# A change to a kernel

A Trainium2 kernel in raw Bass. Each change is traced through the code before it is run; then its result is given, and at the end why.

## The inputs

From the reference program:

~~~python
kernel_name = 'mk_macaron_d2_jaxref_r8_d0eea1'
~~~

The reference program's inputs, by name, type and shape:

~~~text
L0_attn_hidden_states: float32 [16, 512, 128]
L0_attn_Wq: float32 [128, 128]
L0_attn_bq: float32 [128]
L0_attn_Wk: float32 [128, 128]
L0_attn_bk: float32 [128]
L0_attn_Wv: float32 [128, 128]
L0_attn_bv: float32 [128]
L0_attn_Wo: float32 [128, 128]
L0_attn_bo: float32 [128]
L0_attn_ln_w: float32 [128]
L0_attn_ln_b: float32 [128]
L0_ffn_W: float32 [128, 128]
L0_ffn_b: float32 [128]
L0_ffn_V_r: float32 [128, 32]
L0_ffn_C: float32 [128, 32]
L1_attn_Wq: float32 [128, 128]
L1_attn_bq: float32 [128]
L1_attn_Wk: float32 [128, 128]
L1_attn_bk: float32 [128]
L1_attn_Wv: float32 [128, 128]
L1_attn_bv: float32 [128]
L1_attn_Wo: float32 [128, 128]
L1_attn_bo: float32 [128]
L1_attn_src_blocks: int32 [3]
L1_attn_tgt_blocks: int32 [3]
L1_ffn_gate_w: float32 [8, 128]
L1_ffn_w1: float32 [8, 128, 128]
L1_ffn_w2: float32 [8, 128, 128]
L1_ffn_w3: float32 [8, 128, 128]
L1_ffn_w1s: float32 [1, 128, 128]
L1_ffn_w2s: float32 [1, 128, 128]
L1_ffn_w3s: float32 [1, 128, 128]
~~~

## The kernel

This version passes the check below. Parts that the changes do not touch are left out, as marked.

~~~python
from contextlib import ExitStack
import numpy as np
import concourse.bass as bass
from concourse import mybir
F32 = mybir.dt.float32
F32R = mybir.dt.float32r
I32 = mybir.dt.int32
U32 = mybir.dt.uint32
ALU = mybir.AluOpType
ACT = mybir.ActivationFunctionType
AX_X = mybir.AxisListType.X
P = 128
NB = 16
S = 512
TC = S // P
NH = 16
HD = P // NH
NG = 4
ROWS = 32
NE = 8
EX = NE + 1
HALF = S // 2
MASK_BLOCK = 64
NJ = S // MASK_BLOCK
TOKENS_OF_BLOCK = MASK_BLOCK // NH
EPS = 1e-5
RSQRT_GUESS = float(0x5F3759DF)
ADD0 = 3 * HD
VW = HD + 1
NX = 5
QUADS = 3
B_ST = 0
B_SM = 2
B_UT = 4
B_SIDE, SIDES = 5, 3
WIN = 8
TURN = 12 * WIN
SM_AT = (0, 1, 2, 3, 5, 6, 8, 9)
JOB = 10
UNIT = 1.75
S1_AT = (0, 8, 24, 40)
S2_AT = (48, 64, 80, 88)
S2_MAX_AT = (31, 42, 63, 73)
L1_AT = (16, 32, 56, 72)
L1_MAX_AT = (0, 10, 21, 52)
SIDE_EVENTS = frozenset("ffn_xt ffn_y p0_xt p0_qkv p0_op turn state rows o_t o_y m_xt m_logits m_gt m_gu m_down "
                        "p1_xt p1_qkv p1_op".split())
HOP = 0.8
LAG = {
    "act": {n: HOP for n in "st ffn_xt p0_xt p1_xt o_t m_xt p0_op p1_op state m_gt m_gu".split()},
    "dve": {**{n: HOP for n in "sm ffn_y p0_qkv p1_qkv turn rows o_y m_logits m_down m_probs".split()},
            "m_gu": 2 * HOP},
    "pool": {**{n: HOP for n in "ffn_stats p0_stats p1_stats m_stats p0_sums p0_hi p1_hi m_index".split()},
             "turn": 2 * HOP},
    "sp": {"m_gt": 2 * HOP, "p1_values": HOP},
    "pe": {},
}
class Timeline:
    def __init__(self):
        self.marks = []
    def at(self, pos, name, *args):
        self.marks.append((pos, len(self.marks), name, args))
    def close(self):
        self.no, self.use, count, numbered = {}, {}, {}, []
        ends, uses, moved = [-1e9] * SIDES, [0] * SIDES, {}
        marks = sorted(self.marks, key=lambda m: m[:2], reverse=True)
        def put_back(mark):
            at = len(marks)
            while at and marks[at - 1][:2] < mark[:2]:
                at -= 1
            marks.insert(at, mark)
        while marks:
            pos, i, name, args = marks.pop()
            key = (name,) + args
            if name in SIDE_EVENTS:
                half = moved.get(key[:-1]) if name == "m_down" and args[-1] else None
                if half is not None:
                    bank, first = half
                    if pos < first + 0.7:
                        put_back((first + 0.7, i, name, args))
                        continue
                else:
                    bank = min(range(SIDES), key=lambda k: ends[k])
                    if pos < ends[bank] + 0.15:
                        put_back((ends[bank] + 0.15, i, name, args))
                        continue
                    self.use[key] = bank, uses[bank]
                    uses[bank] += 1
                    if name == "m_down":
                        moved[key[:-1]] = bank, pos
                ends[bank] = pos + (1e6 if name == "m_down" and half is None else 0) + \
                    max(LAG[e].get(name, 0) for e in ("act", "dve"))
            n = count[name] = count.get(name, -1) + 1
            self.no[key] = n
            numbered.append((pos, i, name, args, n))
        self.order = {e: sorted(numbered, key=lambda m: (m[0] + lag.get(m[2], 0), m[1])) for e, lag in LAG.items()}
        return self
def window(t, start, kind, b, g):
    for i in range(WIN):
        t.at(start + i, "st", kind, b, g, i)
    for kc in range(TC):
        t.at(start + 2 * kc + 3.3, "pv", kind, b, g, kc)
    t.at(start + 10.2, "uts", kind, b, g)
    t.at(start + 11.2, "turn", kind, b, g)
    if kind == "S1":
        t.at(start + 14.2, "state", b, g)
def max_job(t, start, kind, b, g):
    seen = [0, 0]
    for slot in SM_AT:
        half = (start + slot + 1) % 2
        t.at(start + slot + 0.01, "sm", kind, b, g, half, seen[half])
        seen[half] += 1
    t.at(start + JOB + 0.6, "mx", kind, b, g)
    t.at(start + JOB + 1.2, "rows", kind, b, g)
def ffn_events(t, start, b, k):
    t.at(start, "ffn_stats", b, k)
    t.at(start + 1.4, "ffn_xt", b, k)
    t.at(start + 2.4, "ffn_bias", b, k)
    t.at(start + 4.2, "ffn_y", b, k)
def moe_events(t, start, units, b, k):
    t.at(start, "m_stats", b, k)
    t.at(start + 1.4, "m_xt", b, k)
    t.at(start + 3.8, "m_logits", b, k)
    t.at(start + 5.2, "m_probs", b, k)
    t.at(start + 7, "m_index", b, k)
    t.at(start + 9.2, "m_gt", b, k)
    for e in range(EX):
        t.at(units + 2 * UNIT * e - 2, "m_xe", b, k, e)
        for h in range(2):
            t.at(units + UNIT * (2 * e + h) + 0.5, "m_gu", b, k, e, h)
    for tc in range(TC):
        for part in range(2):
            t.at(units + 2 * UNIT * EX + 1.4 + 2 * tc + part, "m_down", b, k, tc, part)
def moe_length():
    return 2 * UNIT * EX + 10
def timeline():
    t = Timeline()
    for b in range(NB):
        t0 = b * TURN
        t.at(t0 - 60, "load", b)
        ffn_events(t, t0 - 37, b, 0)
        p = t0 - 30.5
        t.at(p, "p0_stats", b)
        t.at(p + 1.4, "p0_xt", b)
        t.at(p + 4, "p0_res", b)
        for tc in range(TC):
            t.at(p + 4.6 + tc, "p0_qkv", b, tc)
        t.at(p + 9.4, "p0_squares", b)
        t.at(p + 11.5, "p0_sums", b)
        for i in range(2):
            t.at(p + 17 + i, "p0_hi", b, i)
        for g, at in enumerate((-11, -9, -5, 2)):
            for i in range(2):
                t.at(t0 + at + i + 0.4, "p0_op", b, g, i)
        for g in range(NG):
            window(t, t0 + S1_AT[g], "S1", b, g)
            window(t, t0 + S2_AT[g], "S2", b, g)
            max_job(t, t0 + S2_MAX_AT[g], "S2", b, g)
            window(t, t0 + 2 * TURN + L1_AT[g], "L1", b, g)
            max_job(t, t0 + 2 * TURN + L1_MAX_AT[g], "L1", b, g)
        o = t0 + TURN + 5
        t.at(o + 0.4, "o_t", b, 0)
        t.at(o + 1.9, "o_y", b, 0)
        ffn_events(t, o + 3.2, b, 1)
        moe_events(t, o + 8.5, t0 + TURN + 30, b, 0)
        p = t0 + TURN + 72
        t.at(p, "p1_stats", b)
        t.at(p + 1.4, "p1_xt", b)
        t.at(p + 2.4, "p1_res", b)
        for tc in range(TC):
            t.at(p + 4.2 + tc, "p1_qkv", b, tc)
        t.at(p + 8, "p1_values", b)
        for i in range(2):
            t.at(p + 8.2 + i, "p1_hi", b, i)
            for n in range(TC):
                t.at(p + 11.4 + 4 * i + n, "p1_op", b, n, i)
        o = t0 + 2 * TURN + 85
        t.at(o + 0.4, "o_t", b, 1)
        t.at(o + 1.9, "o_y", b, 1)
        if b < NB - 2:
            units = t0 + 3 * TURN + 72
            moe_events(t, t0 + 3 * TURN + 54, units, b, 1)
        else:
            units = o + (17 if b == NB - 1 else 27)
            moe_events(t, o + 3.2, units, b, 1)
        t.at(units + moe_length(), "store", b)
    return t.close()
def signals(nc, ctx, names):
    return {n: ctx.enter_context(nc.semaphore(n)) for n in names.split()}
def build(nc, x, ffn_wT, ffn_vT, ffn_cT, ffn_b, wqkv0, bqkv0, wo0, bo0, lnw, lnb,
          wqkv1, bqkv1, wo1, bo1, src, tgt, gateT, w13, w2, ident, consts, out):
    line = timeline()
    order, no, use = line.order, line.no, line.use
    with ExitStack() as ctx:
        def sb(name, shape, dt=F32):
            return ctx.enter_context(nc.sbuf_tensor(name, shape, dt))
        ps = ctx.enter_context(nc.psum_tensor("ps", [P, 8, 512], F32))
        gates_dram = [nc.dram_tensor(f"gates_dram{i}", [EX * S], F32).ap() for i in range(2)]
        id_sb = sb("id_sb", [P, P])
        con = sb("con", [P, 25])
        weff = sb("weff", [P, P])
        wqkv = [sb(f"wqkv_{i}", [P, 3 * P]) for i in range(2)]
        bqkv = [sb(f"bqkv_{i}", [P, 3 * P]) for i in range(2)]
        wo = [sb(f"wo_{i}", [P, P]) for i in range(2)]
        bo = [sb(f"bo_{i}", [P, P]) for i in range(2)]
        bffn = sb("bffn", [P, P])
        gate_w = sb("gate_w", [P, NE])
        w13_sb = sb("w13_sb", [P, EX, 2, P])
        w2_sb = sb("w2_sb", [P, EX, P])
        maskb = sb("maskb", [P, NJ])
        X = [sb(f"X{i}", [P, TC, P]) for i in range(NX)]
        xT_a = sb("xT_a", [P, S])
        xT_b = sb("xT_b", [P, S])
        xT_m = [sb(f"xT_m{i}", [P, S]) for i in range(2)]
        O = [sb(f"O{i}", [P, TC, P]) for i in range(2)]
        OT = xT_b
        stack0 = [sb(f"stack0{n}", [P, TC * NH, ROWS]) for n in "kq"]
        stack1 = [sb(f"stack1{n}", [P, NH * TC, ROWS]) for n in "kq"]
        qstack = sb("qstack", [P, TC * NG, ROWS])
        kT = [sb(f"kT{i}", [P, NG * S], F32R) for i in range(2)]
        qT = [sb(f"qT{i}", [P, NG * S], F32R) for i in range(2)]
        v_sb = [[sb(f"v{a}_{i}", [P, TC * NH * VW + ROWS - VW]) for i in range(2)] for a in range(2)]
        v_tok = sb("v_tok", [P, NH, TC, VW])
        qk = [sb(f"qk{i}", [P, TC, 2 * P]) for i in range(2)]
        probs = sb("probs", [P, QUADS, NG, S])
# ... lines 226 to 236 left out
        G = sb("G", [P, EX * S])
        gT = sb("gT", [EX, S])
        xe = [sb(f"xe{i}", [P, S]) for i in range(2)]
        th = [sb(f"th{i}", [P, HALF]) for i in range(2)]
        hid = sb("hid", [P, EX, S])
        lg = sb("lg", [P, TC, NE])
        lmax = sb("lmax", [P, TC])
# ... lines 244 to 248 left out
        pick = [sb(f"pick{i}", [P, TC, NE]) for i in range(2)]
        gate = sb("gate", [P, TC, EX])
        loaded = ctx.enter_context(nc.semaphore("loaded"))
        zeroed = ctx.enter_context(nc.semaphore("zeroed"))
        prep = ctx.enter_context(nc.semaphore("prep"))
        weff_psum = ctx.enter_context(nc.semaphore("weff_psum"))
        folded = ctx.enter_context(nc.semaphore("folded"))
# ... lines 256 to 262 left out
        hit = pr[:, 0:3, :]
        w13_flat = w13_sb[:].rearrange("p e k d -> p (e k d)")
        loads = [
            (id_sb[:], ident), (con[:], consts), (weff[:], ffn_wT), (vT, ffn_vT), (cT, ffn_cT),
            (wqkv[0][:], wqkv0), (wqkv[1][:], wqkv1), (wo[0][:], wo0), (wo[1][:], wo1),
            (lnw_sb, lnw), (lnb_sb, lnb), (gate_w[:], gateT), (w13_flat, w13), (w2_sb[:], w2),
# ... lines 269 to 273 left out
        with nc.Block() as setup:
            @setup.sync
            def _(sp):
                for dst, source in loads:
                    sp.dma_start(dst, source).then_inc(loaded, 16)
                sp.wait_ge(loaded, 16 * len(loads))
            @setup.gpsimd
            def _(pool):
                zero = [stack0[0][:], stack0[1][:], qstack[:], mx[:], v_tok[:],
                        v_sb[0][0][:], v_sb[0][1][:], v_sb[1][0][:], v_sb[1][1][:]]
                for t in zero:
                    nc.gpsimd.memset(t, 0.0).then_inc(zeroed, 1)
                pool.wait_ge(zeroed, len(zero))
                ones = [stack0[0][:, :, ADD0:ADD0 + 1], v_tok[:, :, :, HD:HD + 1]]
                ones += [v[:, 0:TC * NH * VW].rearrange("p (x e) -> p x e", e=VW)[:, :, HD:HD + 1] for v in v_sb[0]]
                for t in ones:
                    nc.gpsimd.memset(t, 1.0).then_inc(zeroed, 1)
            @setup.tensor
            def _(pe):
                pe.wait_ge(loaded, 16 * len(loads))
                nc.tensor.matmul(ps[:, 0, 0:P], vT, cT, start=True, stop=True).then_inc(weff_psum, 1)
                pe.wait_ge(prep, 5)
                nc.tensor.matmul(ps[:, 1, 0:P], cmat, weff[:], start=True, stop=True)
                nc.tensor.matmul(ps[:, 1, P:P + NE], cmat, gate_w[:], start=True, stop=True)
                nc.tensor.matmul(ps[:, 1, HALF:S], cmat, w13_flat[:, 4 * S:4 * S + HALF], start=True, stop=True)
                nc.tensor.matmul(ps[:, 2, 0:3 * P], cmat, scaled, start=True, stop=True)
                nc.tensor.matmul(ps[:, 3, 0:3 * P], lnb_sb.to_broadcast([P, P]), wqkv[0][:], start=True, stop=True)
                nc.tensor.matmul(ps[:, 0, 0:3 * P], cmat, wqkv[1][:], start=True, stop=True)
                for i in range(4):
                    ins = nc.tensor.matmul(ps[:, 4 + i, :], cmat, w13_flat[:, i * S:(i + 1) * S], start=True, stop=True)
                ins.then_inc(folded, 1)
            @setup.vector
            def _(dve):
                n = [0]
                def link(ins):
                    n[0] += 1
                    ins.then_inc(prep, 1)
                    dve.wait_ge(prep, n[0])
                scale = float(HD) ** -0.5
                dve.wait_ge(loaded, 16 * len(loads))
                link(nc.vector.tensor_scalar(cmat, id_sb[:], -1.0 / P, None, ALU.add))
                link(nc.vector.tensor_scalar(scaled, wqkv[0][:], lnw_sb, None, ALU.mult))
                link(nc.vector.tensor_scalar(wqkv[1][:, 0:P], wqkv[1][:, 0:P], scale, None, ALU.mult))
# ... lines 317 to 323 left out
                for r in range(3):
# ... lines 325 to 328 left out
                    link(nc.vector.tensor_scalar(hit[:, r, :], hit[:, r, :], pairs_f[:, 0, r:r + 1], None, ALU.mult))
                    link(nc.vector.tensor_tensor(maskb[:], con[:, 0:NJ] if r == 0 else maskb[:], hit[:, r, :],
                                                 ALU.max))
                link(nc.vector.tensor_scalar(maskb[:], maskb[:], -1.0, 1e9, ALU.add, ALU.mult))
                for tile, row in zip(stack1, (con[:, NJ:2 * NJ], maskb[:])):
# ... lines 334 to 341 left out
                for i in range(4):
                    link(nc.vector.tensor_copy(w13_flat[:, i * S:(i + 1) * S], ps[:, 4 + i, :]))
                link(nc.vector.tensor_copy(w13_flat[:, 4 * S:4 * S + HALF], ps[:, 1, HALF:S]))
        x_loaded = [ctx.enter_context(nc.semaphore(f"x_loaded{i}")) for i in range(2)]
        stored = [ctx.enter_context(nc.semaphore(f"stored{i}")) for i in range(2)]
        side_full = [ctx.enter_context(nc.semaphore(f"side_full{i}")) for i in range(SIDES)]
        side_read = [ctx.enter_context(nc.semaphore(f"side_read{i}")) for i in range(SIDES)]
        gates_in = [ctx.enter_context(nc.semaphore(f"gates_in{i}")) for i in range(3)]
        sem = signals(nc, ctx, "dve_step pool_step "
# ... lines 351 to 354 left out
                               "p1_var p1_r p1_res p1_hi p1_lo v_moved "
                               "m_var m_r m_shifted m_exped m_indexed m_gated gates_out m_xe m_tanh")
        o_part = (sem["o0_part"], sem["o1_part"])
        x_dram = x.rearrange("b (c p) d -> b p c d", p=P)
        out_dram = out.rearrange("b (c p) d -> b p c d", p=P)
        def side_bank(key):
            return ps[:, B_SIDE + use[key][0], :]
        def filled(key):
            return side_full[use[key][0]], use[key][1] + 1
        def read(key):
            return side_read[use[key][0]], use[key][1] + 1
        def full_signal(key):
            return side_full[use[key][0]]
        def read_signal(key):
            return side_read[use[key][0]]
        def tok(b):
            return X[b % NX]
        def window_no(kind, b, g):
            return no[("uts", kind, b, g)]
        def job_no(kind, b, g):
            return no[("mx", kind, b, g)]
        def run_no(b, k):
            return no[("m_stats", b, k)]
        def layer(kind):
            return 1 if kind == "L1" else 0
        def values_of(kind, b):
            return v_sb[layer(kind)][b % 2]
        def x_ready(b, k):
            if k == 0:
                return x_loaded[b % 2], 16 * (b // 2 + 1)
            return sem["o_added"], no[("o_y", b, 0)] + 1
        def moe_x_ready(b, k):
            if k == 0:
                return sem["ffn_done"], no[("ffn_y", b, 1)] + 1
            return sem["o_added"], no[("o_y", b, 1)] + 1
        gu_of = {no[key]: key for key in use if key[0] == "m_gu"}
        def play(engine, steps):
            for _, _, name, args, n in order[engine]:
                if name in steps:
                    steps[name](n, *args)
        block = ctx.enter_context(nc.Block())
        @block.sync
        def _(sp):
            def load(n, b):
                if b >= NX:
                    sp.wait_ge(stored[(b - NX) % 2], 16 * ((b - NX) // 2 + 1))
                sp.dma_start(tok(b)[:], x_dram[b]).then_inc(x_loaded[b % 2], 16)
            def m_gt(n, b, k):
                sp.wait_ge(*read(("m_gt", b, k)))
                sp.dma_start(gates_dram[n % 2].rearrange("(e s) -> e s", e=EX), gT[:]).then_inc(sem["gates_out"], 16)
                sp.wait_ge(sem["gates_out"], 16 * (n + 1))
                if n:
                    sp.wait_ge(sem["m_xe"], EX * n)
                for c in range(3):
                    cols = slice(c * 3 * S, (c + 1) * 3 * S)
                    sp.dma_start(G[:, cols], gates_dram[n % 2][cols].partition_broadcast(P)).then_inc(gates_in[c], 16)
            def p1_values(n, b):
                sp.wait_ge(*read(("p1_qkv", b, TC - 1)))
                v = v_sb[1][b % 2][:, 0:TC * NH * VW].rearrange("p (k g x) -> p k g x", k=TC, g=NG)
                source = v_tok[:].rearrange("p (k q) c e -> p k q (c e)", q=NG)
                for g in range(NG):
                    for q in range(NG):
                        sp.dma_start(v[ROWS * q:ROWS * (q + 1), :, g, :],
                                     source[ROWS * g:ROWS * (g + 1), :, q, :]).then_inc(sem["v_moved"], 16)
            def store(n, b):
                sp.wait_ge(*read(("m_down", b, 1, TC - 1, 0)))
                sp.dma_start(out_dram[b], tok(b)[:]).then_inc(stored[b % 2], 16)
            play("sp", dict(load=load, m_gt=m_gt, p1_values=p1_values, store=store))
            for i in range(2):
                sp.wait_ge(stored[i], 16 * (NB // 2))
        @block.tensor
        def _(pe):
            def take_side(key):
                if use[key][1]:
                    pe.wait_ge(side_read[use[key][0]], use[key][1])
                return side_bank(key)
            def turn_chunks(key, blocks):
                bank = take_side(key)
                for i, t in enumerate(blocks):
                    ins = nc.tensor.transpose(bank[:, i * P:(i + 1) * P], t, id_sb[:])
                ins.then_inc(full_signal(key), 1)
            def project(key, xT, weight, width):
                bank = take_side(key)
                for tc in range(TC):
                    ins = nc.tensor.matmul(bank[:, tc * width:(tc + 1) * width], xT[:, tc * P:(tc + 1) * P], weight,
                                           start=True, stop=True)
                ins.then_inc(full_signal(key), 1)
            def token_chunks(b):
                return [tok(b)[:, tc, :] for tc in range(TC)]
            def ffn_xt(n, b, k):
                pe.wait_ge(*x_ready(b, k))
                turn_chunks(("ffn_xt", b, k), token_chunks(b))
            def ffn_y(n, b, k):
                pe.wait_ge(*read(("ffn_xt", b, k)))
                project(("ffn_y", b, k), xT_a, weff[:], P)
            def p0_xt(n, b):
                pe.wait_ge(sem["ffn_done"], no[("ffn_y", b, 0)] + 1)
                turn_chunks(("p0_xt", b), token_chunks(b))
            def p1_xt(n, b):
                pe.wait_ge(*read(("m_down", b, 0, TC - 1, 0)))
                turn_chunks(("p1_xt", b), token_chunks(b))
            def qkv(key, xT, a, tc):
                bank = take_side(key)
                nc.tensor.matmul(bank[:, 0:3 * P], xT[:, tc * P:(tc + 1) * P], wqkv[a][:],
                                 start=True, stop=True).then_inc(full_signal(key), 1)
            def p0_qkv(n, b, tc):
                pe.wait_ge(*read(("p0_xt", b)))
                qkv(("p0_qkv", b, tc), xT_a, 0, tc)
            def p1_qkv(n, b, tc):
                pe.wait_ge(*read(("p1_xt", b)))
                qkv(("p1_qkv", b, tc), xT_b, 1, tc)
            def p0_op(n, b, g, i):
                pe.wait_ge(sem["p0_lo"], 2 * b + i + 1)
                turn_chunks(("p0_op", b, g, i),
                            [stack0[i][:, tc * NH + NG * g:tc * NH + NG * (g + 1), :] for tc in range(TC)])
            def p1_op(n, b, c, i):
                pe.wait_ge(sem["p1_lo"], 2 * b + i + 1)
                turn_chunks(("p1_op", b, c, i), [stack1[i][:, TC * h:TC * (h + 1), :] for h in range(NG * c, NG * c + NG)])
            def st(n, kind, b, g, i):
                a = layer(kind)
                if i == 0 and kind == "S1":
                    pe.wait_ge(*read(("p0_op", b, g, 1)))
                elif i == 0:
                    pe.wait_ge(sem["rows_added"], job_no(kind, b, g) + 1)
                if n:
                    pe.wait_ge(sem["exp_done"], n)
                for h in range(2):
                    j, kc = 2 * (i % 2) + h, i // 2
                    rows = slice(ROWS * j, ROWS * (j + 1))
                    nc.tensor.matmul(ps[:, B_ST + h, :],
                                     kT[a][rows, g * S + kc * P:g * S + (kc + 1) * P], qT[a][rows, g * S:(g + 1) * S],
                                     start=True, stop=True).then_inc(sem["st_ready"], 1)
            def pv(n, kind, b, g, kc):
                w = window_no(kind, b, g)
                v = values_of(kind, b)
                if kc == 0:
                    if kind == "S1":
                        pe.wait_ge(*read(("p0_qkv", b, TC - 1)))
                    if kind == "L1":
                        pe.wait_ge(sem["v_moved"], 16 * 16 * (b + 1))
                    if w:
                        pe.wait_ge(sem["ut_copied"], w)
                pe.wait_ge(sem["exp_done"], 2 * (n + 1))
                for j in range(NG):
                    at = (kc * NH + NG * g + j) * VW
                    ins = nc.tensor.matmul(ps[ROWS * j:ROWS * (j + 1), B_UT, :], v[:, at:at + ROWS],
                                           probs[:, n % QUADS, j, :], start=(kc == 0), stop=(kc == TC - 1))
                ins.then_inc(sem["pv_done"], 1)
            def turn(n, kind, b, g):
                pe.wait_ge(sem["ut_copied"], n + 1)
                turn_chunks(("turn", kind, b, g), [uts[:, tc * P:(tc + 1) * P] for tc in range(TC)])
            def state(n, b, g):
                pe.wait_ge(sem["state_lo"], n + 1)
                turn_chunks(("state", b, g), [qstack[:, NG * tc:NG * (tc + 1), :] for tc in range(TC)])
            def sm(n, kind, b, g, half, tc):
                a = layer(kind)
                if n % (2 * TC) == 0 and a == 0:
                    pe.wait_ge(*read(("state", b, g)))
                elif n % (2 * TC) == 0:
                    pe.wait_ge(*read(("p1_op", b, TC - 1, 0)))
                    pe.wait_ge(*read(("p1_op", b, TC - 1, 1)))
                if n:
                    pe.wait_ge(sem["sm_read"], n)
                for h in range(2):
                    j = 2 * half + h
                    rows = slice(ROWS * j, ROWS * (j + 1))
                    nc.tensor.matmul(ps[:, B_SM + h, :], qT[a][rows, g * S + tc * P:g * S + (tc + 1) * P],
                                     kT[a][rows, g * S:(g + 1) * S], start=True, stop=True).then_inc(sem["sm_ready"], 1)
            def rows(n, kind, b, g):
                pe.wait_ge(sem["mx_ready"], n + 1)
                turn_chunks(("rows", kind, b, g), [mx[:, NG * tc:NG * (tc + 1), :] for tc in range(TC)])
            def o_t(n, b, a):
                pe.wait_ge(o_part[a], NG * (b + 1))
                turn_chunks(("o_t", b, a), [O[a][:, tc, :] for tc in range(TC)])
            def o_y(n, b, a):
                pe.wait_ge(*read(("o_t", b, a)))
                project(("o_y", b, a), OT, wo[a][:], P)
            def m_xt(n, b, k):
                pe.wait_ge(*moe_x_ready(b, k))
                turn_chunks(("m_xt", b, k), token_chunks(b))
            def m_logits(n, b, k):
                pe.wait_ge(*read(("m_xt", b, k)))
                project(("m_logits", b, k), xT_m[n % 2], gate_w[:], NE)
            def m_gt(n, b, k):
                pe.wait_ge(sem["m_gated"], n + 1)
                bank = take_side(("m_gt", b, k))
                for tc in range(TC):
                    ins = nc.tensor.transpose(bank[0:EX, tc * P:(tc + 1) * P], gate[:, tc, :], id_sb[:])
                ins.then_inc(full_signal(("m_gt", b, k)), 1)
            def m_gu(n, b, k, e, h):
                run, key = run_no(b, k), ("m_gu", b, k, e, h)
                if h == 0:
                    pe.wait_ge(sem["m_xe"], EX * run + e + 1)
                bank = take_side(key)
                source = xe[(EX * run + e) % 2][:, HALF * h:HALF * (h + 1)]
                for i in range(2):
                    ins = nc.tensor.matmul(bank[:, HALF * i:HALF * (i + 1)], w13_sb[:, e, i, :], source,
                                           start=True, stop=True)
                ins.then_inc(full_signal(key), 1)
            def m_down(n, b, k, tc, part):
                key = ("m_down", b, k, tc, 0)
                if part == 0:
                    pe.wait_ge(*read(("m_gu", b, k, NE, tc // 2)))
                    take_side(key)
                for e in ((0, 1, 2, 3, 4), (5, 6, 7, 8))[part]:
                    ins = nc.tensor.matmul(side_bank(key)[:, 0:P], hid[:, e, tc * P:(tc + 1) * P], w2_sb[:, e, :],
                                           start=(e == 0), stop=(e == EX - 1))
                if part == 1:
                    ins.then_inc(full_signal(key), 1)
            play("pe", dict(ffn_xt=ffn_xt, ffn_y=ffn_y, p0_xt=p0_xt, p0_qkv=p0_qkv, p0_op=p0_op, st=st, pv=pv, turn=turn,
                      state=state, sm=sm, rows=rows, o_t=o_t, o_y=o_y, m_xt=m_xt, m_logits=m_logits, m_gt=m_gt,
                      m_gu=m_gu, m_down=m_down, p1_xt=p1_xt, p1_qkv=p1_qkv, p1_op=p1_op))
        @block.scalar
        def _(act):
            def copy_out(key, dst):
                act.wait_ge(*filled(key))
                nc.scalar.activation(dst, side_bank(key), ACT.Copy).then_inc(read_signal(key), 1)
            def ffn_xt(n, b, k):
                copy_out(("ffn_xt", b, k), xT_a[:])
            def p0_xt(n, b):
                copy_out(("p0_xt", b), xT_a[:])
            def p1_xt(n, b):
                copy_out(("p1_xt", b), xT_b[:])
            def o_t(n, b, a):
                copy_out(("o_t", b, a), OT[:])
            def m_xt(n, b, k):
                if n >= 2:
                    act.wait_ge(sem["m_xe"], EX * (n - 1))
                copy_out(("m_xt", b, k), xT_m[n % 2][:])
            def p0_op(n, b, g, i):
                copy_out(("p0_op", b, g, i), (kT, qT)[i][0][:, g * S:(g + 1) * S])
            def p1_op(n, b, c, i):
                key = ("p1_op", b, c, i)
                dst = (kT, qT)[i][1][:].rearrange("p (g c t) -> p c g t", g=NG, c=NH)[:, NG * c:NG * (c + 1), :, :]
                act.wait_ge(*filled(key))
                nc.scalar.activation(dst, side_bank(key).rearrange("p (c g t) -> p c g t", c=NG, g=NG),
                                     ACT.Copy).then_inc(read_signal(key), 1)
            def st(n, kind, b, g, i):
                quad = n // 2
                if n % 2 == 0 and quad >= QUADS:
                    act.wait_ge(sem["pv_done"], quad - QUADS + 1)
                j = 2 * (n % 2)
                act.wait_ge(sem["st_ready"], 2 * (n + 1))
                nc.scalar.activation(probs[:, quad % QUADS, j:j + 2, :], ps[:, B_ST:B_ST + 2, :],
                                     ACT.Exp).then_inc(sem["exp_done"], 1)
            def uts_copy(n, kind, b, g):
                act.wait_ge(sem["pv_done"], TC * (n + 1))
                dst, source = uts[:], ps[:, B_UT, :]
                if kind == "L1":
                    dst = dst.rearrange("p (t c) -> p c t", c=NH)
                    source = source.rearrange("p (c t) -> p c t", c=NH)
                nc.scalar.activation(dst, source, ACT.Copy).then_inc(sem["ut_copied"], 1)
            def state(n, b, g):
                copy_out(("state", b, g), qT[0][:, g * S:(g + 1) * S])
            def m_probs(n, b, k):
                act.wait_ge(sem["m_shifted"], n + 1)
                nc.scalar.activation(el[:], el[:], ACT.Exp).then_inc(sem["m_exped"], 1)
            def m_gt(n, b, k):
                key = ("m_gt", b, k)
                act.wait_ge(*filled(key))
                if n:
                    act.wait_ge(sem["gates_out"], 16 * n)
                nc.scalar.activation(gT[:], side_bank(key)[0:EX, :], ACT.Copy).then_inc(read_signal(key), 1)
            def m_gu(n, b, k, e, h):
                key = ("m_gu", b, k, e, h)
                act.wait_ge(*filled(key))
                if n >= 2:
                    act.wait_ge(*read(gu_of[n - 2]))
                nc.scalar.activation(th[n % 2][:], side_bank(key)[:, 0:HALF], ACT.Tanh,
                                     scale=0.5).then_inc(sem["m_tanh"], 1)
            play("act", dict(ffn_xt=ffn_xt, p0_xt=p0_xt, p1_xt=p1_xt, o_t=o_t, m_xt=m_xt, p0_op=p0_op, p1_op=p1_op, st=st,
                      uts=uts_copy, state=state, m_probs=m_probs, m_gt=m_gt, m_gu=m_gu))
        @block.vector
        def _(dve):
            steps = [0]
            def link(ins):
                steps[0] += 1
                ins.then_inc(sem["dve_step"], 1)
                dve.wait_ge(sem["dve_step"], steps[0])
            def guess(y, v):
                return nc.vector.tensor_scalar(y.bitcast(I32), v.bitcast(I32), -0.5, RSQRT_GUESS, ALU.mult, ALU.add)
            def moments(b, mv):
                for tc in range(TC):
                    ins = nc.vector.bn_stats(stats[:, tc, :], tok(b)[:, tc, :])
                link(ins)
                for tc in range(TC):
                    ins = nc.vector.bn_aggr(mv[:, tc, :], stats[:, tc, :])
                link(ins)
            def norm_input(b, mv, nt, signal):
                moments(b, mv)
                link(nc.vector.tensor_scalar(nt[:, 0, :], mv[:, :, 1], EPS, None, ALU.add))
                guess(nt[:, 1, :], nt[:, 0, :]).then_inc(signal, 1)
            def ffn_stats(n, b, k):
                dve.wait_ge(*x_ready(b, k))
                norm_input(b, f_mv, f_n, sem["ffn_var"])
            def ffn_y(n, b, k):
                key = ("ffn_y", b, k)
                dve.wait_ge(sem["ffn_r"], n + 1)
                dve.wait_ge(sem["ffn_biased"], n + 1)
                dve.wait_ge(*filled(key))
                for tc in range(TC):
# ... lines 656 to 658 left out
                    if tc < TC - 1:
                        continue
                    ins.then_inc(read_signal(key), 1)
                dve.wait_ge(*read(key))
                dve.sem_inc(sem["ffn_done"], 1)
            def p0_stats(n, b):
                dve.wait_ge(sem["ffn_done"], no[("ffn_y", b, 0)] + 1)
                moments(b, p0_mv)
                nc.vector.tensor_scalar(p0_n[:, 0, 0:TC], p0_mv[:, :, 1], EPS, None, ALU.add)
                link(nc.vector.tensor_scalar(p0_n[:, 0, TC:2 * TC], p0_mv[:, :, 1], 1.0 + EPS, EPS * EPS,
                                             ALU.mult, ALU.add))
                guess(p0_n[:, 1, :], p0_n[:, 0, :]).then_inc(sem["p0_var"], 1)
            def qkv(key, a, tc, r, v_dst):
                dve.wait_ge(*filled(key))
                bank = side_bank(key)
                nc.vector.scalar_tensor_tensor(out=qk[a][:, tc, :], in0=bank[:, 0:2 * P], scalar=r,
                                               in1=bqkv[a][:, 0:2 * P], op0=ALU.mult, op1=ALU.add)
                nc.vector.scalar_tensor_tensor(out=v_dst, in0=bank[:, 2 * P:3 * P].rearrange("p (h d) -> p h d", d=HD),
                                               scalar=r, in1=bqkv[a][:, 2 * P:3 * P].rearrange("p (h d) -> p h d", d=HD),
                                               op0=ALU.mult, op1=ALU.add).then_inc(read_signal(key), 1)
            def p0_qkv(n, b, tc):
                if tc == 0:
                    dve.wait_ge(sem["p0_r"], b + 1)
                v = v_sb[0][b % 2][:, 0:TC * NH * VW].rearrange("p (k h e) -> p k h e", k=TC, h=NH)
                qkv(("p0_qkv", b, tc), 0, tc, p0_n[:, 1, TC + tc:TC + tc + 1], v[:, tc, :, 0:HD])
            def p0_sums(n, b):
                dve.wait_ge(sem["p0_squared"], b + 1)
                link(nc.vector.tensor_reduce(norm[:, 0, :].rearrange("p (x w) -> p x w", w=2),
                                             stack0[0][:, :, 0:2 * HD].rearrange("p x (w d) -> p x w d", d=HD),
                                             AX_X, ALU.add))
                link(nc.vector.tensor_scalar(norm[:, 0, :], norm[:, 0, :], 1e-24, None, ALU.max))
                guess(norm[:, 1, :], norm[:, 0, :]).then_inc(sem["p0_summed"], 1)
            def heads0(i):
                return stack0[i][:].rearrange("p (c h) e -> p c h e", c=TC)
            def heads1(i):
                return stack1[i][:].rearrange("p (h c) e -> p c h e", c=TC)
            def source_of(a, i):
                off = P if i == 0 else 0
                return qk[a][:, :, off:off + P].rearrange("p c (h d) -> p c h d", d=HD)
            def p0_hi(n, b, i):
                dve.wait_ge(sem["p0_unit"], b + 1)
                nc.vector.tensor_copy(heads0(i)[:, :, :, 0:HD].bitcast(F32R), source_of(0, i)).then_inc(sem["p0_hi"], 1)
            def p1_stats(n, b):
                dve.wait_ge(*read(("m_down", b, 0, TC - 1, 0)))
                norm_input(b, p1_mv, p1_n, sem["p1_var"])
            def p1_qkv(n, b, tc):
                if tc == 0:
                    dve.wait_ge(sem["p1_r"], b + 1)
                    if b:
                        dve.wait_ge(sem["v_moved"], 16 * 16 * b)
                qkv(("p1_qkv", b, tc), 1, tc, p1_n[:, 1, tc:tc + 1], v_tok[:, :, tc, 0:HD])
            def p1_hi(n, b, i):
                if i == 0:
                    dve.wait_ge(*read(("p1_qkv", b, TC - 1)))
                nc.vector.tensor_copy(heads1(i)[:, :, :, 0:HD].bitcast(F32R), source_of(1, i)).then_inc(sem["p1_hi"], 1)
            def turn(n, kind, b, g):
                key = ("turn", kind, b, g)
                bank = side_bank(key).rearrange("p (x e) -> p x e", e=ROWS)
                dve.wait_ge(*filled(key))
                link(nc.vector.reciprocal(rden[:], bank[:, :, HD]))
                inv = rden[:].unsqueeze(2).to_broadcast([P, TC * NG, HD])
                if kind == "S1":
                    nc.vector.tensor_tensor(st8[:], bank[:, :, 0:HD], inv, ALU.mult).then_inc(read_signal(key), 1)
                    dve.wait_ge(*read(key))
                    nc.vector.tensor_copy(qstack[:, :, 0:HD].bitcast(F32R), st8[:]).then_inc(sem["state_hi"], 1)
                    return
                a = layer(kind)
                heads = O[a][:].rearrange("p c (h d) -> p c h d", d=HD)
                heads = heads[:, :, NG * g:NG * g + NG, :] if a == 0 else heads[:, :, g:NH:NG, :]
                nc.vector.tensor_tensor(heads, bank[:, :, 0:HD].rearrange("p (c j) d -> p c j d", c=TC),
                                        inv.rearrange("p (c j) d -> p c j d", c=TC),
                                        ALU.mult).then_inc(read_signal(key), 1)
                dve.wait_ge(*read(key))
                dve.sem_inc(o_part[a], 1)
            def sm(n, kind, b, g, half, tc):
                dve.wait_ge(sem["sm_ready"], 2 * (n + 1))
                nc.vector.tensor_reduce(negmax[job_no(kind, b, g) % 2][:, tc, 2 * half:2 * half + 2],
                                        ps[:, B_SM:B_SM + 2, :], AX_X, ALU.max, negate=True).then_inc(sem["sm_read"], 1)
            def mx_fill(n, kind, b, g):
                dve.wait_ge(sem["sm_read"], 2 * TC * (n + 1))
                nc.vector.tensor_copy(mx[:, :, ADD0:ROWS],
                                      negmax[n % 2][:].rearrange("p c j -> p (c j)").unsqueeze(2)
                                      .to_broadcast([P, TC * NG, ROWS - ADD0])).then_inc(sem["mx_ready"], 1)
            def rows(n, kind, b, g):
                key = ("rows", kind, b, g)
                target = qT[layer(kind)][:, g * S:(g + 1) * S]
                dve.wait_ge(*filled(key))
                nc.vector.tensor_tensor(target, side_bank(key), target.bitcast(F32), ALU.add).then_inc(read_signal(key), 1)
                dve.wait_ge(*read(key))
                dve.sem_inc(sem["rows_added"], 1)
            def o_y(n, b, a):
                key = ("o_y", b, a)
                dve.wait_ge(sem[("p0_res", "p1_res")[a]], b + 1)
                dve.wait_ge(*filled(key))
                flat = tok(b)[:].rearrange("p c d -> p (c d)")
                nc.vector.tensor_tensor(flat, side_bank(key), flat, ALU.add).then_inc(read_signal(key), 1)
                dve.wait_ge(*read(key))
                dve.sem_inc(sem["o_added"], 1)
            def m_stats(n, b, k):
                dve.wait_ge(*moe_x_ready(b, k))
                norm_input(b, m_mv, m_n, sem["m_var"])
            def m_logits(n, b, k):
                key = ("m_logits", b, k)
                dve.wait_ge(sem["m_r"], n + 1)
                dve.wait_ge(*filled(key))
                r = m_n[:, 1, :].unsqueeze(2).to_broadcast([P, TC, NE])
                nc.vector.tensor_tensor(lg[:], side_bank(key)[:, 0:TC * NE].rearrange("p (c e) -> p c e", e=NE), r,
                                        ALU.mult).then_inc(read_signal(key), 1)
                dve.wait_ge(*read(key))
                link(nc.vector.tensor_reduce(lmax[:], lg[:], AX_X, ALU.max))
                nc.vector.tensor_tensor(el[:], lg[:], lmax[:].unsqueeze(2).to_broadcast([P, TC, NE]),
                                        ALU.subtract).then_inc(sem["m_shifted"], 1)
            def m_probs(n, b, k):
                dve.wait_ge(sem["m_exped"], n + 1)
                link(nc.vector.tensor_reduce(lmax[:], el[:], AX_X, ALU.add))
                link(nc.vector.reciprocal(lmax[:], lmax[:]))
                link(nc.vector.tensor_tensor(pr[:], el[:], lmax[:].unsqueeze(2).to_broadcast([P, TC, NE]), ALU.mult))
            def m_index(n, b, k):
# ... lines 777 to 787 left out
                ins.then_inc(sem["m_indexed"], 1)
            def m_gu(n, b, k, e, h):
                key = ("m_gu", b, k, e, h)
                dve.wait_ge(sem["m_tanh"], n + 1)
                link(nc.vector.scalar_tensor_tensor(out=th[n % 2][:], in0=th[n % 2][:], scalar=1.0,
                                                    in1=side_bank(key)[:, 0:HALF], op0=ALU.add, op1=ALU.mult))
                nc.vector.tensor_tensor(hid[:, e, HALF * h:HALF * (h + 1)], side_bank(key)[:, HALF:S], th[n % 2][:],
                                        ALU.mult).then_inc(read_signal(key), 1)
            def m_down(n, b, k, tc, part):
                if part == 0:
                    return
                key = ("m_down", b, k, tc, 0)
                dve.wait_ge(*filled(key))
                nc.vector.tensor_tensor(tok(b)[:, tc, :], side_bank(key)[:, 0:P], tok(b)[:, tc, :],
                                        ALU.add).then_inc(read_signal(key), 1)
# ... lines 803 to 806 left out
        def _(pool):
            steps = [0]
            def link(ins):
                steps[0] += 1
                ins.then_inc(sem["pool_step"], 1)
                pool.wait_ge(sem["pool_step"], steps[0])
            def newton(nt):
                v, y, t = nt[:, 0, :], nt[:, 1, :], nt[:, 2, :]
                for i in range(3):
                    link(nc.gpsimd.tensor_tensor(t, y, y, ALU.mult))
                    link(nc.gpsimd.tensor_tensor(t, t, v, ALU.mult))
                    link(nc.gpsimd.tensor_scalar(t, t, -0.5, 1.5, ALU.mult, ALU.add))
                    ins = nc.gpsimd.tensor_tensor(y, y, t, ALU.mult)
                    if i < 2:
                        link(ins)
                return ins
            def wide(tile):
                return tile[:].unsqueeze(1).to_broadcast([P, TC, P])
            def per_token(tile):
                return tile.unsqueeze(2).to_broadcast([P, TC, P])
            def ffn_stats(n, b, k):
                pool.wait_ge(sem["ffn_var"], n + 1)
                newton(f_n).then_inc(sem["ffn_r"], 1)
            def ffn_bias(n, b, k):
                pool.wait_ge(*filled(("ffn_xt", b, k)))
                nc.gpsimd.tensor_tensor(tok(b)[:], tok(b)[:], wide(bffn), ALU.add).then_inc(sem["ffn_biased"], 1)
            def p0_stats(n, b):
                pool.wait_ge(sem["p0_var"], b + 1)
                newton(p0_n).then_inc(sem["p0_r"], 1)
            def p0_res(n, b):
                pool.wait_ge(sem["p0_r"], b + 1)
                pool.wait_ge(*filled(("p0_xt", b)))
                nc.gpsimd.tensor_tensor(p0_m[:, 0, :], p0_mv[:, :, 0], p0_n[:, 1, 0:TC], ALU.mult)
                link(nc.gpsimd.tensor_scalar(p0_m[:, 1, :], p0_n[:, 1, 0:TC], 1.0, None, ALU.add))
                link(nc.gpsimd.tensor_tensor(tok(b)[:], tok(b)[:], per_token(p0_m[:, 1, :]), ALU.mult))
                link(nc.gpsimd.tensor_tensor(tok(b)[:], tok(b)[:], per_token(p0_m[:, 0, :]), ALU.subtract))
                nc.gpsimd.tensor_tensor(tok(b)[:], tok(b)[:], wide(bo[0]), ALU.add).then_inc(sem["p0_res"], 1)
            def qk_heads(a, i):
                off = P if i == 0 else 0
                return qk[a][:, :, off:off + P].rearrange("p c (h d) -> p c h d", d=HD)
            def heads0(i):
                return stack0[i][:].rearrange("p (c h) e -> p c h e", c=TC)
            def heads1(i):
                return stack1[i][:].rearrange("p (h c) e -> p c h e", c=TC)
            def p0_squares(n, b):
                pool.wait_ge(*read(("p0_qkv", b, TC - 1)))
                for i in range(2):
                    ins = nc.gpsimd.tensor_tensor(heads0(0)[:, :, :, HD * i:HD * (i + 1)], qk_heads(0, i), qk_heads(0, i),
                                                  ALU.mult)
                ins.then_inc(sem["p0_squared"], 1)
            def p0_sums(n, b):
                pool.wait_ge(sem["p0_summed"], b + 1)
                link(newton(norm))
                for i in range(2):
                    inv = norm[:, 1, :].rearrange("p (c h w) -> p c h w", c=TC, w=2)[:, :, :, i:i + 1] \
                        .to_broadcast([P, TC, NH, HD])
                    ins = nc.gpsimd.tensor_tensor(qk_heads(0, i), qk_heads(0, i), inv, ALU.mult)
                ins.then_inc(sem["p0_unit"], 1)
            def low_parts(stacked, source, i, signal):
                lo, dup = (HD, 2 * HD) if i == 0 else (2 * HD, HD)
                nc.gpsimd.tensor_tensor(stacked[:, :, :, lo:lo + HD].bitcast(F32R), source, stacked[:, :, :, 0:HD],
                                        ALU.subtract)
                nc.gpsimd.tensor_copy(stacked[:, :, :, dup:dup + HD], stacked[:, :, :, 0:HD]).then_inc(signal, 1)
            def p0_hi(n, b, i):
                pool.wait_ge(sem["p0_hi"], n + 1)
                low_parts(heads0(i), qk_heads(0, i), i, sem["p0_lo"])
            def p1_stats(n, b):
                pool.wait_ge(sem["p1_var"], b + 1)
                newton(p1_n).then_inc(sem["p1_r"], 1)
            def p1_res(n, b):
                pool.wait_ge(*filled(("p1_xt", b)))
                nc.gpsimd.tensor_tensor(tok(b)[:], tok(b)[:], wide(bo[1]), ALU.add).then_inc(sem["p1_res"], 1)
            def p1_hi(n, b, i):
                pool.wait_ge(sem["p1_hi"], n + 1)
                low_parts(heads1(i), qk_heads(1, i), i, sem["p1_lo"])
            def turn(n, kind, b, g):
                if kind == "S1":
                    m = no[("state", b, g)]
                    pool.wait_ge(sem["state_hi"], m + 1)
                    nc.gpsimd.tensor_tensor(qstack[:, :, 2 * HD:3 * HD].bitcast(F32R), st8[:], qstack[:, :, 0:HD],
                                            ALU.subtract)
                    nc.gpsimd.tensor_copy(qstack[:, :, HD:2 * HD], qstack[:, :, 0:HD]).then_inc(sem["state_lo"], 1)
            def m_stats(n, b, k):
                pool.wait_ge(sem["m_var"], n + 1)
                newton(m_n).then_inc(sem["m_r"], 1)
            def m_index(n, b, k):
                pool.wait_ge(sem["m_indexed"], n + 1)
                r = m_n[:, 1, :].unsqueeze(2)
                link(nc.gpsimd.tensor_tensor(pick[0][:], pick[0][:], pick[1][:], ALU.add))
                link(nc.gpsimd.tensor_tensor(pick[0][:], pick[0][:], pr[:], ALU.mult))
                nc.gpsimd.tensor_copy(gate[:, :, NE:EX], r)
                nc.gpsimd.tensor_tensor(gate[:, :, 0:NE], pick[0][:], r.to_broadcast([P, TC, NE]),
                                        ALU.mult).then_inc(sem["m_gated"], 1)
            def m_xe(n, b, k, e):
                run = run_no(b, k)
                if e == 0:
                    pool.wait_ge(*read(("m_xt", b, k)))
                if e % 3 == 0:
                    pool.wait_ge(gates_in[e // 3], 16 * (run + 1))
                if n >= 2:
                    pool.wait_ge(*filled(gu_of[2 * n - 3]))
                nc.gpsimd.tensor_tensor(xe[n % 2][:], xT_m[run % 2][:], G[:, e * S:(e + 1) * S],
                                        ALU.mult).then_inc(sem["m_xe"], 1)
            play("pool", dict(ffn_stats=ffn_stats, ffn_bias=ffn_bias, p0_stats=p0_stats, p0_res=p0_res, p0_squares=p0_squares,
                      p0_sums=p0_sums, p0_hi=p0_hi, p1_stats=p1_stats, p1_res=p1_res, p1_hi=p1_hi, turn=turn,
                      m_stats=m_stats, m_index=m_index, m_xe=m_xe))
def kernel(**inputs):
# ... lines 914 to 916 left out
    def cat(*ws):
        return np.ascontiguousarray(np.concatenate(ws, axis=-1))
# ... lines 919 to 925 left out
    consts = np.concatenate([static, own[:, None] == blocks, np.tile(blocks, (P, 1)), own[:, None]], 1)
# ... lines 927 to 942 left out
    args = {k: nc.dram_tensor(f"in_{k}", v.shape, mybir.dt.from_np(v.dtype), kind="ExternalInput").ap()
            for k, v in arrays.items()}
    shape = arrays["x"].shape
    args["out"] = nc.dram_tensor("out_0", shape, F32, kind="ExternalOutput").ap()
# ... lines 947 to 950 left out
~~~

## The check

Each version is built for the chip and then run in the instruction-level simulator with its race detector on. The run must end, and the outputs must be finite and agree with the reference within bounds. A version can fail by a data race, a semaphore race, a deadlock, NaN or inf, wrong values, a read of memory that it has not written, or a refusal by the build. The simulator fills memory that was never written with NaN and refuses most reads of bytes that still belong to an earlier tile.

## Change 1, to the kernel above

~~~diff
--- before.py
+++ after.py
@@ -43,8 +43,16 @@
 S2_MAX_AT = (31, 42, 63, 73)
 L1_AT = (16, 32, 56, 72)
 L1_MAX_AT = (0, 10, 21, 52)
+LAST = (NB - 1) * TURN
+L1_END = {NB - 2: tuple(LAST + TURN + i for i in (6, 16, 26, 36)), NB - 1: tuple(LAST + TURN + i for i in (86, 96, 106, 116))}
+L1_MAX_END = 14
+UNIT_END = 1.1
+OUT1_END = {NB - 2: LAST + TURN + 48, NB - 1: LAST + TURN + 128}
+MOE0_END = LAST + TURN + 24
+P1_END = LAST + TURN + 55
+MOE1_END = {NB - 3: LAST + TURN + 47, NB - 2: LAST + TURN + 76, NB - 1: LAST + TURN + 144}
 SIDE_EVENTS = frozenset("ffn_xt ffn_y p0_xt p0_qkv p0_op turn state rows o_t o_y m_xt m_logits m_gt m_gu m_down "
-                        "p1_xt p1_qkv p1_op".split())
+                        "p1_xt p1_qkv p1_op warm".split())
 HOP = 0.8
 LAG = {
     "act": {n: HOP for n in "st ffn_xt p0_xt p1_xt o_t m_xt p0_op p1_op state m_gt m_gu".split()},
@@ -85,6 +93,10 @@
                         put_back((ends[bank] + 0.15, i, name, args))
                         continue
                     self.use[key] = bank, uses[bank]
+                    if name == "warm":
+                        ends[bank] = pos + 0.3
+                        numbered.append((pos, i, name, args, count.setdefault(name, 0)))
+                        continue
                     uses[bank] += 1
                     if name == "m_down":
                         moved[key[:-1]] = bank, pos
@@ -98,6 +110,8 @@
 def window(t, start, kind, b, g):
     for i in range(WIN):
         t.at(start + i, "st", kind, b, g, i)
+        if b == 0 and kind != "L1" or b == 1 and kind == "S1" or b == NB - 1 and kind == "L1":
+            t.at(start + i + 0.5, "warm", kind, b, g, i)
     for kc in range(TC):
         t.at(start + 2 * kc + 3.3, "pv", kind, b, g, kc)
     t.at(start + 10.2, "uts", kind, b, g)
@@ -117,7 +131,7 @@
     t.at(start + 1.4, "ffn_xt", b, k)
     t.at(start + 2.4, "ffn_bias", b, k)
     t.at(start + 4.2, "ffn_y", b, k)
-def moe_events(t, start, units, b, k):
+def moe_events(t, start, units, unit, b, k):
     t.at(start, "m_stats", b, k)
     t.at(start + 1.4, "m_xt", b, k)
     t.at(start + 3.8, "m_logits", b, k)
@@ -125,14 +139,13 @@
     t.at(start + 7, "m_index", b, k)
     t.at(start + 9.2, "m_gt", b, k)
     for e in range(EX):
-        t.at(units + 2 * UNIT * e - 2, "m_xe", b, k, e)
+        t.at(units + 2 * unit * e - 2, "m_xe", b, k, e)
         for h in range(2):
-            t.at(units + UNIT * (2 * e + h) + 0.5, "m_gu", b, k, e, h)
+            t.at(units + unit * (2 * e + h) + 0.5, "m_gu", b, k, e, h)
     for tc in range(TC):
         for part in range(2):
-            t.at(units + 2 * UNIT * EX + 1.4 + 2 * tc + part, "m_down", b, k, tc, part)
-def moe_length():
-    return 2 * UNIT * EX + 10
+            t.at(units + 2 * unit * EX + 1.4 + 2 * tc + part, "m_down", b, k, tc, part)
+    return units + 2 * unit * EX + 10
 def timeline():
     t = Timeline()
     for b in range(NB):
@@ -156,14 +169,19 @@
             window(t, t0 + S1_AT[g], "S1", b, g)
             window(t, t0 + S2_AT[g], "S2", b, g)
             max_job(t, t0 + S2_MAX_AT[g], "S2", b, g)
-            window(t, t0 + 2 * TURN + L1_AT[g], "L1", b, g)
-            max_job(t, t0 + 2 * TURN + L1_MAX_AT[g], "L1", b, g)
+            at = L1_END[b][g] if b in L1_END else t0 + 2 * TURN + L1_AT[g]
+            window(t, at, "L1", b, g)
+            max_job(t, at - L1_MAX_END if b in L1_END else t0 + 2 * TURN + L1_MAX_AT[g], "L1", b, g)
         o = t0 + TURN + 5
         t.at(o + 0.4, "o_t", b, 0)
         t.at(o + 1.9, "o_y", b, 0)
         ffn_events(t, o + 3.2, b, 1)
-        moe_events(t, o + 8.5, t0 + TURN + 30, b, 0)
         p = t0 + TURN + 72
+        if b < NB - 1:
+            moe_events(t, o + 8.5, t0 + TURN + 30, UNIT, b, 0)
+        else:
+            moe_events(t, o + 8.5, MOE0_END, UNIT_END, b, 0)
+            p = P1_END
         t.at(p, "p1_stats", b)
         t.at(p + 1.4, "p1_xt", b)
         t.at(p + 2.4, "p1_res", b)
@@ -174,16 +192,15 @@
             t.at(p + 8.2 + i, "p1_hi", b, i)
             for n in range(TC):
                 t.at(p + 11.4 + 4 * i + n, "p1_op", b, n, i)
-        o = t0 + 2 * TURN + 85
+        o = OUT1_END.get(b, t0 + 2 * TURN + 85)
         t.at(o + 0.4, "o_t", b, 1)
         t.at(o + 1.9, "o_y", b, 1)
-        if b < NB - 2:
-            units = t0 + 3 * TURN + 72
-            moe_events(t, t0 + 3 * TURN + 54, units, b, 1)
+        if b < NB - 3:
+            end = moe_events(t, t0 + 3 * TURN + 54, t0 + 3 * TURN + 72, UNIT, b, 1)
         else:
-            units = o + (17 if b == NB - 1 else 27)
-            moe_events(t, o + 3.2, units, b, 1)
-        t.at(units + moe_length(), "store", b)
+            units = MOE1_END[b]
+            end = moe_events(t, max(o + 3.2, units - 16), units, UNIT_END, b, 1)
+        t.at(end, "store", b)
     return t.close()
 def signals(nc, ctx, names):
     return {n: ctx.enter_context(nc.semaphore(n)) for n in names.split()}
@@ -428,6 +445,9 @@
                 if use[key][1]:
                     pe.wait_ge(side_read[use[key][0]], use[key][1])
                 return side_bank(key)
+            def warm(n, kind, b, g, i):
+                nc.tensor.matmul(take_side(("warm", kind, b, g, i))[:, 0:HALF], id_sb[:], w13_sb[:, 0, :, :],
+                                 start=True, stop=True)
             def turn_chunks(key, blocks):
                 bank = take_side(key)
                 for i, t in enumerate(blocks):
@@ -561,7 +581,7 @@
                                            start=(e == 0), stop=(e == EX - 1))
                 if part == 1:
                     ins.then_inc(full_signal(key), 1)
-            play("pe", dict(ffn_xt=ffn_xt, ffn_y=ffn_y, p0_xt=p0_xt, p0_qkv=p0_qkv, p0_op=p0_op, st=st, pv=pv, turn=turn,
+            play("pe", dict(warm=warm, ffn_xt=ffn_xt, ffn_y=ffn_y, p0_xt=p0_xt, p0_qkv=p0_qkv, p0_op=p0_op, st=st, pv=pv, turn=turn,
                       state=state, sm=sm, rows=rows, o_t=o_t, o_y=o_y, m_xt=m_xt, m_logits=m_logits, m_gt=m_gt,
                       m_gu=m_gu, m_down=m_down, p1_xt=p1_xt, p1_qkv=p1_qkv, p1_op=p1_op))
         @block.scalar
~~~

### Trace

**1. Hunks in order.**
- New constants. TURN = 12·8 = 96, LAST = 15·96 = 1440, LAST+TURN = 1536. L1_END gives b=14 starts 1542, 1552, 1562, 1572 and b=15 starts 1622, 1632, 1642, 1652. L1_MAX_END = 14, MOE0_END = 1560, P1_END = 1591, MOE1_END = 1583, 1612, 1680 for b = 13, 14, 15. "warm" joins SIDE_EVENTS.
- `close()`: a warm takes a side bank, holds it until pos+0.3, and does not raise `uses[bank]`.
- `window`: adds warm events for b=0 (S1, S2), b=1 (S1) and b=15 (L1).
- `moe_events`: takes a `unit` argument and returns its end.
- `timeline`: moves the L1 windows and max jobs of b=14 and 15, the layer-0 MoE and p1 of b=15, the layer-1 output of b=14 and 15, and the layer-1 MoE of b=13, 14, 15.
- PE: new `warm` matmul into `take_side(...)[:, 0:HALF]`, reading `id_sb` and `w13_sb[:, 0]`; `play` registers it.

**2. Warm operands.** `id_sb[:]` is 128×128 and `w13_sb[:, 0, :, :]` is 128×2×128, so 256 fp32 columns go into `[:, 0:256]`, inside one 2 KiB bank. Both tiles are filled in setup, by the load and the DVE fold, before the main block. Operands are in SBUF and the output is in PSUM, as TensorE needs.

**3. Does an unnumbered warm spoil the side-bank counts?** Suppose bank k has had u users. The warm gets `use[key] = (k, u)` and waits `side_read[k] >= u`, so every reader of an earlier user has finished. The next real user also gets index u and makes the same wait. Warm increments neither `side_full` nor `side_read`, so `filled` and `read` stay aligned. The Trainium skill's PSUM page says matmuls start and complete in program order, so the next user's `start=True` write lands after the warm. At u = 0, `if use[key][1]` skips the wait and there is no reader to protect against.

**4. Can a warm land in a bank held between the two m_down parts?** Part 0 sets `ends[bank] = pos + 1e6 + lag`, and warm picks `min(... ends[k])` over three banks, so another bank wins. Warm needs pos at least `ends + 0.15`, where `ends` includes the largest ACT or DVE lag. The read it awaits therefore sits earlier in that reader's order. No cycle comes from this wait.

**5. Does the argument count fit?** `play` calls `steps[name](n, *args)` with args (kind, b, g, i), matching `def warm(n, kind, b, g, i)`. `count.setdefault("warm", 0)` gives n = 0, which is unused. Nothing looks up `no` for a warm key.

**6. Do the st windows still run one after another?** At turn 1440 the slots are 0, 8, ..., 88, ending at 1536. b=14 L1 starts at 1542 with spacing 10 and b=15 L1 starts at 1622. Eight st each, no overlap. The last pv is at start+9.3, uts at +10.2, and ACT takes the next window's first st at +10.8. The next pv at +13.3 waits `ut_copied` from +10.2. The numbering holds.

**7. Are max jobs still after the operands they need?** The job start is now `at - L1_MAX_END`. In an early batch, b=0: `t0 + 2 * TURN + 0` = 192. p1 begins at 96+72 = 168, and the last p1_op (n=3, i=1) is at 168+11.4+4+3 = 186.4. The first sm at 192.01 is later.

For b=14, t0 = 1344. The test `if b < NB - 1` holds, so p = 1344+96+72 = 1512. The p1_op events of i=0 are at 1523.4 to 1526.4 and those of i=1 at 1527.4, 1528.4, 1529.4, 1530.4. The first L1 job starts at 1542−14 = 1528, so slot 0 of SM_AT places its first sm at 1528.01.

**8. Does that sm wait for the late p1_op?** Each job has 8 sm. The job before is S2 b=15 g=3 at 1513, with its last sm at 1522.01, and the b=14 jobs at 1528, 1538, ... do not overlap. Hence n % 8 == 0 on the first sm at 1528.01. With a = 1 the branch runs `pe.wait_ge(*read(("p1_op", b, TC - 1, 0)))` and `pe.wait_ge(*read(("p1_op", b, TC - 1, 1)))`. The second names the event at nominal 1530.4.

**9. Could placement reverse the two?** `put_back` only moves a side event later, and sm is not in SIDE_EVENTS. PE has no lags, so its order is by pos: sm at 1528.01 precedes p1_op(14, 3, 1) at 1530.4 or later. `read(key)` needs `side_read[bank]` to reach use+1. Only the ACT copy of this p1_op supplies that last increment, and ACT waits `filled(key)`, which PE raises only after issuing the transposes. PE is stopped ahead of them in its own stream. Earlier users of the bank supply at most `use` increments. This is a closed cycle on every schedule.

**10. The same place for b=15.** p = 1591, so p1_op(15, 3, 1) is at 1609.4, while the first max job starts at 1622−14 = 1608 with sm at 1608.01. The same inversion appears, though PE would already be stopped at b=14.

**11. MoE neighbours at the tail.** For b=15 layer 0, units = 1560 and 18·1.1 = 19.8, so m_down runs from 1581.2 to 1588.2. Run (13, 1) has units = 1583, so m_gu e=0 h=0 is at 1583.5 and h=1 at 1584.6. Its DVE write of `hid[:, 0, 256:512]` sits at 1586.2, while PE reads those bytes for tc=3 at 1587.2. The DVE m_gu step waits only `m_tanh` and its own link; none covers the earlier m_down. In the earlier version units were at 72 after m_down ended at 69.9 of the turn. This is a possible race on `hid`, but it lies beyond the stop at 1528.

**12. Gates for the tail MoE.** For b=15 layer 0 start = 1549.5: pool m_index is at 1557.3, before m_xe at 1558, and PE m_gt at 1558.7 needs only `m_gated` besides its bank. The pool wait on `gates_in` can be satisfied.

**13. Left-out lines.** Parts of ffn_y, m_index and kernel are unseen; none can reorder PE's sm and p1_op.

**14. Weighing.** The warm matmuls appear sound. The certain fault met first is PE waiting at sm (L1, b=14, g=0) for the read of a p1_op it has yet to issue. The `hid` overlap comes later and would not be reached. The forecast is a hang.

Verdict before the run: it deadlocks (chance of passing: 4 in 100).

### Result

The version deadlocked.

~~~text
DeadlockException: Deadlock detected!
simulate(): machine quiescent with 27 timeline(s) still parked — deadlock:
  core 0 I-20902: parked on SemWait { wait: SyncWait { sync_type: semaphore, id: 114, ant_name: Some("side_read2"), wait_mode: sem_ge_imm, wait_value: Some(562), wait_reg: None }, receive_overhead_ns: 12 }
  core 0 I-28941: parked on SemWait { wait: SyncWait { sync_type: semaphore, id: 111, ant_name: Some("side_full2"), wait_mode: sem_ge_imm, wait_value: Some(561), wait_reg: None }, receive_overhead_ns: 4 }
  core 0 I-38481: parked on SemWait { wait: SyncWait { sync_type: semaphore, id: 124, ant_name: Some("sm_ready"), wait_mode: sem_ge_imm, wait_value: Some(1922), wait_reg: None }, receive_overhead_ns: 7 }
  core 0 I-43394: parked on SemWait { wait: SyncWait { sync_type: semaphore, id: 111, ant_name: Some("side_full2"), wait_mode: sem_ge_imm, wait_value: Some(561), wait_reg: None }, receive_overhead_ns: 35 }
[cut]
~~~

## Trying a fix

Steps 8 to 10 found it. `sm_ready` 1922 is sm 960, the first of job 120 (L1, b=14, g=0); `side_read2` 562 fits its `p1_op` wait. `side_full2` 561 awaits an earlier unissued user. Tail jobs must follow `p1_op`, with dependents moved; step 11's `hid` overlap needs wider MoE spacing.

~~~diff
--- before.py
+++ after.py
@@ -45,11 +45,11 @@
 L1_MAX_AT = (0, 10, 21, 52)
 LAST = (NB - 1) * TURN
-L1_END = {NB - 2: tuple(LAST + TURN + i for i in (6, 16, 26, 36)), NB - 1: tuple(LAST + TURN + i for i in (86, 96, 106, 116))}
+L1_END = {NB - 2: tuple(LAST + TURN + i for i in (12, 22, 32, 42)), NB - 1: tuple(LAST + TURN + i for i in (98, 108, 118, 128))}
 L1_MAX_END = 14
 UNIT_END = 1.1
-OUT1_END = {NB - 2: LAST + TURN + 48, NB - 1: LAST + TURN + 128}
+OUT1_END = {NB - 2: LAST + TURN + 54, NB - 1: LAST + TURN + 140}
 MOE0_END = LAST + TURN + 24
-P1_END = LAST + TURN + 55
-MOE1_END = {NB - 3: LAST + TURN + 47, NB - 2: LAST + TURN + 76, NB - 1: LAST + TURN + 144}
+P1_END = LAST + TURN + 61
+MOE1_END = {NB - 3: LAST + TURN + 54, NB - 2: LAST + TURN + 83, NB - 1: LAST + TURN + 156}
 SIDE_EVENTS = frozenset("ffn_xt ffn_y p0_xt p0_qkv p0_op turn state rows o_t o_y m_xt m_logits m_gt m_gu m_down "
                         "p1_xt p1_qkv p1_op warm".split())
~~~

The first L1 jobs of b=14 and b=15 now start at 1534 and 1620, after nominal last `p1_op` positions 1530.4 and 1615.4. MoE (13,1) first issues `m_gu` at 1590.5, after m_down (15,0) at 1588.2; (14,1) starts at 1619.5, after 1618.2. Output and p1 positions keep `xT_b` uses apart. The remaining risk is a side event displaced past a tail dependency, or another shared buffer race hidden by the first stop. Chance of passing: 83 in 100.

The patched version passed the check.

The run confirms that the patched version ends with outputs in bounds and no race reported; it was not run on a chip. The patch cures the fault by moving dates, with no added wait. It gives up part of the tail's overlap: b=14's L1 windows start 6 later, b=15's 12 later. Warm matmuls and `UNIT_END` stay. By arithmetic `OUT1_END` had to move with b=14's windows: the last of its turns is now at 1589.2 on PE, and the old `o_t` at 1584.4 would have waited ahead of it. The old `MOE1_END` for b=13 would have kept the `hid` race of step 11. The new `P1_END` is spacing for `xT_b`, and no run shows that it is needed.

## Why change 1 failed

The deciding rule is in the code: `play` gives PE one in-order stream by position, so a wait must not precede the PE instruction on which its count depends. Before the change only the dates protected these lines: b=14's first job started at 1536, after the last `p1_op` at 1530.4. A chip would hang too.

The trace in hindsight. The forecast was right. Steps 7 to 9 decided it, and they hold. The first result did not settle step 10's b=15 inversion or step 11's `hid` race, since the run stopped earlier: neither was run. By arithmetic both were real, and the patched version has neither: run (13, 1) has its first `m_gu` at 1590.5, after `m_down` of (15, 0) ends at 1588.2, and b=15's first job starts at 1620, after its last `p1_op` at 1615.4. No step rested on left-out lines.

To carry over. When start times in a static schedule are moved, recompute for each moved batch the position of every wait against the instructions of the same in-order engine on which its count depends, directly or through another engine. Here that meant the first `sm` of a max job against the last `p1_op`.
